# A change to a kernel

A Trainium2 kernel in raw Bass. Each change is traced through the code before it is run; then its result is given, and at the end why.

## The inputs

From the reference program:

~~~python
kernel_name = 'mk_xattn_ffn_d2_seqx_r8_ca89b7'
~~~

The reference program's inputs, by name, type and shape:

~~~text
x: float32 [64, 128, 128]
fside_BxSxS_0: float32 [64, 128, 128]
ctx_1024: float32 [64, 120, 128]
L0_xattn_Wq: float32 [128, 128]
L0_xattn_bq: float32 [128]
L0_xattn_Wk: float32 [128, 128]
L0_xattn_bk: float32 [128]
L0_xattn_Wv: float32 [128, 128]
L0_xattn_bv: float32 [128]
L0_xattn_Wp: float32 [128, 128]
L0_xattn_bp: float32 [128]
L0_ffn_wqkv: float32 [24, 128]
L0_ffn_w1: float32 [8, 704, 128]
L0_ffn_w2: float32 [8, 128, 352]
L1_xattn_W_q: float32 [128, 128]
L1_xattn_b_q: float32 [128]
L1_xattn_W_k: float32 [128, 128]
L1_xattn_b_k: float32 [128]
L1_xattn_W_v: float32 [128, 128]
L1_xattn_b_v: float32 [128]
L1_xattn_W_o: float32 [128, 128]
L1_xattn_b_o: float32 [128]
L1_ffn_Wg: float32 [8, 128]
L1_ffn_bg: float32 [8]
L1_ffn_W1: float32 [8, 64, 128]
L1_ffn_W2: float32 [8, 128, 64]
~~~

## The kernel

This version passes the check below. Parts that the changes do not touch are left out, as marked.

~~~python
import concourse.bass as bass
from concourse import mybir
from contextlib import ExitStack, contextmanager
import numpy as np
F32 = mybir.dt.float32
BF16 = mybir.dt.bfloat16
I32 = mybir.dt.int32
ACT = mybir.ActivationFunctionType
ALU = mybir.AluOpType
AX = mybir.AxisListType
B, S, D = 64, 128, 128
H, DH = 16, 8
SC = 120
E = 8
GB = 4
# ... lines 16 to 36 left out
        self.pair, self.par = pair, par
# ... lines 38 to 46 left out
def wait(eng, sem, value):
    if isinstance(value, int) and value <= 0:
        return
    eng.wait_ge(sem, value)
def wait_apart(eng, sem, value, passed):
    if isinstance(value, int):
        return wait(eng, sem, value)
    eng.wait_ge(sem, value)
    eng.sem_inc(passed, 1)
# ... lines 56 to 63 left out
def attention_layer(nc, x_in, x_out, side, ctx_in, layer, consts, route, ys=None):
    first = layer == 0
# ... lines 66 to 70 left out
    MT_PER_B = H // HPB
    MT_PER_U = MT_PER_B // 2
# ... lines 73 to 123 left out
    def job_done(gj, name, b=0):
        k = [j[2:] for j in jobs].index((name, b))
        return job_no(gj + -job_group(*jobs[k]), k) + 1 if gj.exists else 0
    with ExitStack() as c:
# ... lines 128 to 131 left out
        x_t = two(lambda p: sb(f"x{p}", [S, GB, D]))
# ... lines 133 to 135 left out
        stats = sb("stats", [S, GB, 6])
        mv = sb("mv", [S, GB, 2])
# ... lines 138 to 158 left out
        out_t = two(lambda p: sb(f"out{p}", [S, GB, D]))
        if not first:
            base_t = two(lambda p: sb(f"base{p}", [S, GB, D]))
            y_t = two(lambda p: sb(f"y{p}", [S, GB, TOP, D]))
            slot = two(lambda p: sb(f"slot{p}", [S, GB, TOP], mybir.dt.uint32))
# ... lines 164 to 175 left out
        if not first:
            gathered, x2_stored = two(lambda p: sem(f"gathered{p}")), two(lambda p: sem(f"x2_stored{p}"))
            slot_ready, gate_ready, first_added, summed = (sem(n) for n in ("slot_ready", "gate_ready", "first_added", "summed"))
# ... lines 179 to 181 left out
        aggregated, rstd_ready, normed = sem("aggregated"), sem("rstd_ready"), sem("normed")
        stats_ready, eps_added = sem("stats_ready"), sem("eps_added")
        misc_filled, misc_emptied = sem("misc_filled"), sem("misc_emptied")
# ... lines 185 to 187 left out
        passed = sem("passed")
# ... lines 189 to 199 left out
        def jobs_at(g, u, place, engines_jobs=None):
            return [(k, j) for k, j in enumerate(jobs) if j[:2] == (u, place) and job_runs(g, j)
                    and (engines_jobs is None or j[2] in engines_jobs)]
        if first:
            rt = Router(nc, c, route, sem, out_t, misc, passed, misc_filled, misc_emptied, job_done)
# ... lines 205 to 208 left out
        def _(sp):
            def step(g):
                p, g1, g2, g3, g4, gm = g.par, g + 1, g + 2, g + 3, g + 4, g + -1
# ... lines 212 to 245 left out
                if g2.exists:
# ... lines 247 to 252 left out
                    def load_k(b):
                        sp.dma_start(
                            k_st[p][0:TERM_ROWS, b].rearrange("r h s -> r (h s)"),
                            k_scr[p, b].rearrange("a (d h) s -> (a d) (h s)", d=DH).unsqueeze(0)
                            .to_broadcast([NPART, NPART * DH, H * NK])).then_inc(st_loaded[p][b], 16)
# ... lines 258 to 265 left out
                    for b in range(GB):
# ... lines 267 to 269 left out
                        for a in range(NPART):
                            rows = slice(a * NPART * DH, (a + 1) * NPART * DH)
                            sp.dma_start(
                                q_st[p][rows, b].rearrange("r h s -> r (h s)"),
                                q_scr[p, b, a].rearrange("(d h) s -> d (h s)", d=DH).unsqueeze(0)
                                .to_broadcast([NPART, DH, H * S])).then_inc(st_loaded[p][b], 16)
# ... lines 276 to 279 left out
        def _(pool):
            def split(src, parts, done, links):
                r = rem[:, :, 0:src.shape[-1]]
                nc.gpsimd.tensor_tensor(r, src, parts[:, :, 0], ALU.subtract).then_inc(split_step, 1)
# ... lines 284 to 286 left out
                nc.gpsimd.tensor_tensor(parts[:, :, 2], r, parts[:, :, 1], ALU.subtract).then_inc(done, 1)
# ... lines 288 to 291 left out
            def step(g):
                g1, g2, g3 = g + 1, g + 2, g + 3
                if g1.exists and first:
                    wait_apart(pool, pv_done, (g1.n - 1) * UPS, passed)
                    wait_apart(pool, ctx_loaded[g1.par], (g1.pair + 1) * 16, passed)
# ... lines 297 to 299 left out
                if g2.exists:
                    wait_apart(pool, q_split, g2.n, passed)
                    wait_apart(pool, misc_emptied, job_done(g2, "CX" if first else "KP"), passed)
                    split(kf[:], k_parts, k_split, g2.n * 4)
                if g3.exists:
                    wait_apart(pool, aggregated, g3.n + 1, passed)
                    nc.gpsimd.tensor_scalar(rstd[:], mv[:, :, 1], EPS, None, ALU.add).then_inc(eps_added, 1)
                    wait_apart(pool, eps_added, g3.n + 1, passed)
                    nc.gpsimd.tensor_tensor(rstd[:], rstd[:], half_neg[:], ALU.pow).then_inc(rstd_ready, 1)
                if g2.exists:
                    wait_apart(pool, misc_emptied, job_done(g2, "QP"), passed)
                    wait_apart(pool, k_split, g2.n + 1, passed)
                    split(qf[:], q_parts, q_split, g2.n * 4 + 2)
                if g.exists:
                    wait_apart(pool, res_loaded[g.par], (g.pair + 1) * 16, passed)
                    r = res_t[g.par]
                    nc.gpsimd.tensor_tensor(r[:], r[:], bo_bc[:].unsqueeze(1).to_broadcast([S, GB, D]),
                                            ALU.add).then_inc(res_ready, 1)
                if not first and (g + 4).exists:
                    g4 = g + 4
                    wait_apart(pool, slot_ready, g4.n + 1, passed)
                    wait_apart(pool, summed, g4.n - 1, passed)
# ... lines 322 to 336 left out
        def _(act):
            def evac(g, k, job):
                _, _, name, b = job
                gj = g + job_group(*job)
                act.wait_ge(misc_filled, job_no(g, k) + 1)
                n0 = KEYS[0]
                by_batch = lambda n: misc[:, 0:GB * n].rearrange("r (b s) -> r b s", b=GB)
                if name == "FT":
                    ins = nc.scalar.copy(srcT[gj.par][:], by_batch(n0))
                elif name == "QP":
                    wait(act, q_split, gj.n)
                    wait(act, q_written, gj.n * 16)
                    for dst in (qf[:], q_parts[:, :, 0]):
                        ins = nc.scalar.activation(dst, by_batch(S), ACT.Identity, bias=bq[:], scale=float(DH) ** -0.5)
                elif name == "KP":
                    wait(act, k_split, gj.n)
                    wait(act, k_written, gj.n * 16)
                    for dst in (kf[:, :, 0:n0], k_parts[:, :, 0, 0:n0]):
                        ins = nc.scalar.activation(dst, by_batch(n0), ACT.Identity, bias=bk[:], scale=1.0)
                elif name == "CX":
                    wait(act, k_split, gj.n)
                    wait(act, k_written, gj.n * 16)
                    for dst in (kf[:, :, S:], k_parts[:, :, 0, S:]):
                        ins = nc.scalar.copy(dst, by_batch(SC))
                elif name == "MT":
                    pr = b // 2
                    if (gj + -1).exists:
                        act.wait_ge(shift_loaded[(gj + -1).par][pr], ((gj + -1).pair + 1) * 32)
                    ins = nc.scalar.copy(mT[pr][:], misc_bf)
                elif name in ("RX", "RQ", "RC"):
                    ins = rt.take(act, gj, name)
                ins.then_inc(misc_emptied, 1)
            def send_shifts(gj, pr):
                act.wait_ge(misc_emptied, job_done(gj, "MT", 2 * pr))
# ... lines 371 to 373 left out
            def order_context(g2):
                act.wait_ge(ctx_loaded[g2.par], (g2.pair + 1) * 16)
                wait(act, misc_filled, job_done(g2 + -1, "CX"))
# ... lines 377 to 380 left out
            def fetch_route(g4):
                cell = lambda t: t[:, g4.n] if isinstance(g4.pair, int) else t[:, bass.ds(g4.n, 1)][:, 0]
                wait_apart(act, gathered[g4.par], g4.pair * GB * TOP * 16, passed)
                nc.scalar.copy(slot[g4.par][:].bitcast(F32), cell(route.slots_all).bitcast(F32)).then_inc(slot_ready, 1)
                wait_apart(act, summed, g4.n - 1, passed)
                nc.scalar.copy(gate[g4.par][:], cell(route.gates_all)).then_inc(gate_ready, 1)
            def exponent(g, u, t):
                act.wait_ge(sc_filled, sc_no(g, u, t) + 1)
                wait(act, pv_done, g.n * UPS + u - 1)
                nc.scalar.activation(p_t[t][u % 2][:], ps_sc[(u * NT + t) % 2][0:KEYS[t], :],
                                     ACT.Exp).then_inc(sc_read, 1)
            def step(g):
                for u in range(UPS):
                    for place in range(3):
                        for k, j in jobs_at(g, u, place, ON_ACT):
                            evac(g, k, j)
                        if place < NT and g.exists:
                            exponent(g, u, place)
                        if first and (u, place) == (0, 1) and (g + 2).exists:
# ... lines 400 to 406 stand in the diff
                        if (u, place) == (1, 0) and g.exists:
                            send_shifts(g, 1)
                        if (u, place) == (5, 0) and (g + 1).exists:
                            send_shifts(g + 1, 0)
                    gp, up = prev_unit(g, u)
                    if u % 2 == 0 and gp.exists:
                        act.wait_ge(pv_done, gp.n * UPS + up + 1)
                        wait(act, recip_ready, gp.n * GB + up // 2)
                        nc.scalar.copy(o_sb[:], ps_o[:]).then_inc(o_read, 1)
            run_steps(act, step, LAST_STEP)
        @block.vector
        def _(dve):
            for p in range(2):
                nc.vector.memset(q_st[p][64:SHIFT_ROW].rearrange("r b h s -> r (b h s)").bitcast(I32), 0).then_inc(q_cleared, 1)
# ... lines 421 to 423 left out
            def evac(g, k, job):
                _, _, name, b = job
                gj = g + job_group(*job)
                dve.wait_ge(misc_filled, job_no(g, k) + 1)
                if name == "XT":
                    nc.vector.tensor_copy(xnT[:], misc[:]).then_inc(misc_emptied, 1)
                elif name == "VP":
                    n = KEYS[0]
                    wait(dve, pv_done, (gj.n - 1) * UPS)
                    nc.vector.tensor_tensor(
                        v_t[0][gj.par][:, :, :, 0:DH],
                        misc[0:n, :].rearrange("s (b h d) -> s b h d", b=GB, d=DH),
                        bv_bc[0:n].rearrange("s (h d) -> s h d", d=DH).unsqueeze(1).to_broadcast([n, GB, H, DH]),
                        ALU.add).then_inc(misc_emptied, 1)
                elif name == "OB":
                    o_v = misc[:].rearrange("q (h c) -> q h c", c=32)
                    nc.vector.reciprocal(rden[:], o_v[:, :, DH]).then_inc(recip_ready, 1)
                    dve.wait_ge(recip_ready, gj.n * GB + b + 1)
                    nc.vector.tensor_tensor(att[:, b], o_v[:, :, 0:DH], rden[:].unsqueeze(2).to_broadcast([S, H, DH]),
                                            ALU.mult).then_inc(misc_emptied, 1)
                elif name == "AT":
                    nc.vector.tensor_copy(attT[:], misc[:]).then_inc(misc_emptied, 1)
                elif name == "OP":
                    dve.wait_ge(res_ready, gj.n + 1)
# ... lines 448 to 485 stand in the diff
                nc.vector.tensor_reduce(neg_max[:, b, kk * HPB:(kk + 1) * HPB], v, AX.X, ALU.max,
                                        negate=True).then_inc(max_read, 1)
            def shift_parts(g1, pr):
                dve.wait_ge(max_read, mx_no(g1, 2 * pr + 1, MT_PER_B - 1) + 1)
                wait(dve, misc_filled, job_done(g1 + -1, "MT", 2 * pr))
                mp, m = m_parts[pr], neg_max[:, 2 * pr:2 * pr + 2]
# ... lines 492 to 524 stand in the diff
            mm = nc.tensor.matmul
            def fill(g, k, job):
                _, _, name, b = job
                gj = g + job_group(*job)
                if name in ("RX", "RQ", "RC"):
                    wait(pe, misc_emptied, job_no(g, k))
                    rt.fill(pe, gj, name).then_inc(misc_filled, 1)
                    return
                if name == "MT":
                    wait_apart(pe, m_ready, gj.n * 2 + b // 2 + 1, passed)
                    wait_apart(pe, misc_emptied, job_no(g, k), passed)
                else:
                    wait(pe, misc_emptied, job_no(g, k))
                if name == "XT":
                    pe.wait_ge(normed, gj.n + 1)
                    for j in range(GB):
                        last = nc.tensor.transpose(misc[:, j * S:(j + 1) * S], xn[:, j], ident[:])
                elif name == "QP":
                    last = mm(misc[:], wq[:], xnT[:], start=True, stop=True)
                elif name == "FT":
                    n = KEYS[0]
                    if first:
                        pe.wait_ge(side_loaded[gj.par], (gj.pair + 1) * 16)
                    else:
                        pe.wait_ge(ctx_loaded[gj.par], (gj.pair + 1) * 16)
# ... lines 550 to 575 left out
                last.then_inc(misc_filled, 1)
            def scores(g, u, t):
                b, hf, p = u // 2, u % 2, g.par
                i = sc_no(g, u, t)
                if t == 0 and hf == 0 and b % 2 == 0:
                    pe.wait_ge(shift_loaded[p][b // 2], (g.pair + 1) * 32)
                wait(pe, sc_read, i - 1)
# ... lines 583 to 589 left out
            def max_tile(g, b, k):
                p = g.par
                i = mx_no(g, b, k)
                if k == 0:
                    pe.wait_ge(st_loaded[p][b], (g.pair + 1) * 16 * (NPART + 1))
                wait(pe, max_read, i - 1)
# ... lines 596 to 600 left out
            def weighted_values(g, u, quarter):
                b, hf, p = u // 2, u % 2, g.par
                if u == 0 and quarter == 0:
                    pe.wait_ge(misc_emptied, job_done(g, "VP"))
# ... lines 605 to 632 left out
def diagonal(nc, pool, t, cleared, done):
    nc.gpsimd.memset(t[:], 0.0).then_inc(cleared, 1)
    pool.wait_ge(cleared, 1)
    nc.gpsimd.affine_select(out=t[:], in_=t[:], compare_op=ALU.not_equal, fill=1.0, base=0,
                            pattern=[[-1, t.shape[-1]]], channel_multiplier=1).then_inc(done, 1)
def attention_consts(nc, c, weights, layer):
    Wq, bq_d, Wk, bk_d, Wv, bv_d, Wo, bo_d = weights
    first = layer == 0
# ... lines 641 to 646 left out
    with ExitStack() as p:
# ... lines 648 to 651 left out
        loaded, cleared, made, turned, done = (sem(n) for n in
# ... lines 653 to 655 left out
        def _(sp):
# ... lines 657 to 662 left out
            for t, w in ((bv_bc, bv_d), (bo_bc, bo_d)):
                sp.dma_start(t[:], w.unsqueeze(0).to_broadcast([S, D])).then_inc(loaded, 16)
# ... lines 665 to 669 left out
        def _(pe):
            pe.wait_ge(loaded, 16 * 22)
            pe.wait_ge(made, 1)
# ... lines 673 to 677 left out
        def _(dve):
            dve.wait_ge(loaded, 16 * 22)
            dve.wait_ge(made, 1)
# ... lines 681 to 691 left out
            last.then_inc(done, 1)
            dve.wait_ge(done, 1)
# ... lines 694 to 696 left out
TOP = 2
# ... lines 698 to 710 left out
class Router:
    def __init__(self, nc, c, route, sem, out_t, misc, passed, misc_filled, misc_emptied, job_done):
        self.nc, self.route = nc, route
        self.out_t, self.misc, self.passed = out_t, misc, passed
        self.misc_filled, self.misc_emptied, self.job_done = misc_filled, misc_emptied, job_done
        sb = lambda name, shape, dt=F32: c.enter_context(nc.sbuf_tensor("R_" + name, shape, dt))
        two = lambda f: [f(0), f(1)]
        self.stats, self.mv, self.rstd = sb("stats", [S, GB, 6]), sb("mv", [S, GB, 2]), sb("rstd", [S, GB])
        self.xn = two(lambda p: sb(f"xn{p}", [S, GB, D]))
        self.xnT, self.qkv = sb("xnT", [D, GB * S]), sb("qkv", [S, GB, 3 * E])
        self.products = sb("products", [S, GB, E, E])
        self.exps = sb("exps", [S, GB, E, E])
        self.max, self.sum, self.weighted, self.logits = (sb(n, [S, GB, E]) for n in ("max", "sum", "weighted", "logits"))
        self.top, self.top_i = sb("top", [S, GB, 8]), sb("top_i", [S, GB, 8], mybir.dt.uint32)
        self.idx_f, self.gap, self.e2 = sb("idx_f", [S, GB, TOP]), sb("gap", [S, GB]), sb("e2", [S, GB])
        self.den, self.g0 = sb("den", [S, GB]), sb("g0", [S, GB])
        self.picked, self.picked_pos = sb("picked", [S, GB, TOP, E]), sb("picked_pos", [S, GB, TOP, E])
        self.hits = sb("hits", [S, GB, E], BF16)
        self.ranks, self.pos = sb("ranks", [S, GB + 1, E]), sb("pos", [S, GB, E])
        self.slot_f = sb("slot_f", [S, GB, TOP])
        self.slot = two(lambda p: sb(f"slot{p}", [S, GB, TOP], mybir.dt.uint32))
        (self.stats_ready, self.aggregated, self.eps_added, self.rstd_ready, self.normed, self.shifted, self.exp_ready,
         self.gap_ready, self.e2_ready, self.hits_ready, self.slot_ready, self.order) = (sem("R_" + n) for n in (
# ... lines 734 to 813 stand in the diff
        if name == "RQ":
            return self.nc.scalar.copy(self.qkv[:].rearrange("s b e -> s (b e)"), self.misc[:, 0:GB * 3 * E])
        return self.nc.scalar.copy(self.ranks[:].rearrange("s b e -> s (b e)"), self.misc[:, 0:(GB + 1) * E])
    def exponents(self, act, g):
        act.wait_ge(self.shifted, g.n + 1)
        self.nc.scalar.activation(self.exps[:], self.products[:], ACT.Exp).then_inc(self.exp_ready, 1)
    def gap_exponent(self, act, g):
        act.wait_ge(self.gap_ready, g.n + 1)
        self.nc.scalar.activation(self.e2[:], self.gap[:], ACT.Exp).then_inc(self.e2_ready, 1)
    def fill(self, pe, g, name):
        mm = self.nc.tensor.matmul
        if name == "RX":
            pe.wait_ge(self.normed, g.n + 1)
            for b in range(GB):
                last = self.nc.tensor.transpose(self.misc[:, b * S:(b + 1) * S], self.xn[g.par][:, b], self.route.ident[:])
        elif name == "RQ":
            for b in range(GB):
                last = mm(self.misc[:, b * 3 * E:(b + 1) * 3 * E], self.xnT[:, b * S:(b + 1) * S], self.route.wT[:],
                          start=True, stop=True)
        else:
            pe.wait_ge(self.hits_ready, g.n + 1)
            hits = self.hits[:].rearrange("s b e -> s (b e)")
            for b in range(GB + 1):
                for earlier in range(b):
                    last = mm(self.misc[:, b * E:(b + 1) * E], self.route.ones[:], hits[:, earlier * E:(earlier + 1) * E],
                              start=(earlier == 0), stop=(b == GB and earlier == b - 1))
                if b < GB:
                    last = mm(self.misc[:, b * E:(b + 1) * E], self.route.before[:], hits[:, b * E:(b + 1) * E],
                              start=(b == 0), stop=True)
        return last
    def deviation(self, pool, g):
        wait_apart(pool, self.aggregated, g.n + 1, self.passed)
        self.nc.gpsimd.tensor_scalar(self.rstd[:], self.mv[:, :, 1], EPS, None, ALU.add).then_inc(self.eps_added, 1)
        wait_apart(pool, self.eps_added, g.n + 1, self.passed)
        self.nc.gpsimd.tensor_tensor(self.rstd[:], self.rstd[:], self.route.half_neg[:], ALU.pow).then_inc(self.rstd_ready, 1)
    def scatter(self, pool, g):
        wait_apart(pool, self.slot_ready, g.n + 1, self.passed)
        for b in range(GB):
            for k in range(TOP):
                self.nc.gpsimd.indirect_dma_start(
                    out=self.route.xs, out_offset=bass.IndirectOffsetOnAxis(ap=self.slot[g.par][:, b, k:k + 1], axis=0),
                    in_=self.xn[g.par][:, b], in_offset=None).then_inc(self.scattered[g.par], 16)
    def scattering_done(self, pool):
# ... lines 857 to 865 stand in the diff
        sb = lambda name, shape, dt=F32: c.enter_context(nc.sbuf_tensor("route_" + name, shape, dt))
        self.xs = xs
        self.gates_all, self.slots_f = sb("gates_all", [S, NG, GB, TOP]), sb("slots_f", [S, NG * GB * TOP])
        self.count, self.region0 = sb("count", [S, E]), sb("region0", [S, E])
        self.iota_e, self.iota_ei = sb("iota_e", [S, E]), sb("iota_ei", [S, E], I32)
        self.slots_all = sb("slots_all", [S, NG, GB, TOP], mybir.dt.uint32)
        self.tile_row, self.tile_expert = sb("tile_row", [1, TILES], I32), sb("tile_expert", [1, TILES], I32)
def router_consts(nc, c, wqkv, route, ident, half_neg):
    sb = lambda name, shape, dt=F32: c.enter_context(nc.sbuf_tensor("RC_" + name, shape, dt))
    route.ident, route.half_neg = ident, half_neg
    route.before, route.ones, route.wT = sb("before", [128, 128], BF16), sb("ones", [128, 128], BF16), sb("wT", [D, 3 * E])
    with ExitStack() as p:
        w_raw = p.enter_context(nc.sbuf_tensor("RC_w_raw", [3 * E, D], F32))
        ps = p.enter_context(nc.psum_tensor("RC_ps", [D, 3 * E], F32))
        sem = p.enter_context(phase_semaphores(nc, "RC_"))
        w_loaded, w_turned, made = sem("w_loaded"), sem("w_turned"), sem("made")
# ... lines 882 to 894 left out
        def _(pool):
            n = [0]
            def done(ins):
                n[0] += 1
                ins.then_inc(made, 1)
                pool.wait_ge(made, n[0])
# ... lines 901 to 907 left out
def expert_tiles(nc, ys, w1, w2, route):
    xs, tile_row, tile_expert = route.xs, route.tile_row, route.tile_expert
    NB1 = E * 2 * F // 128
    with ExitStack() as c:
# ... lines 912 to 918 left out
        NX = 4
        x_t = [sb(f"x{i}", [S, D]) for i in range(NX)]
# ... lines 921 to 935 left out
        order, ends_ready, table_ready, zeroed, iotas_made = (sem(n) for n in ("order", "ends_ready", "table_ready", "zeroed", "iotas_made"))
        loaded, cleared, made = sem("loaded"), sem("cleared"), sem("made")
# ... lines 938 to 942 left out
        passed = sem("passed")
# ... lines 944 to 964 left out
        def _(sp):
# ... lines 966 to 974 left out
            for e in range(E):
                row = sp.value_load(end_row[0:1, e:e + 1], min_val=e * REGION, max_val=e * REGION + TOKENS)
                sp.dma_start(xs[bass.ds(row, S)], zeros[:]).then_inc(zeroed, 16)
            sp.wait_ge(zeroed, 2 * E * 16)
            sp.wait_ge(table_ready, 1)
            def step(t, i, turn):
                tl, tll = t + 3, (i + 3) % U
                if has(tl):
                    wait_apart(sp, x_turned, tl - U + 1, passed)
                    r = row_of(sp, tl)
                    sp.dma_start(x_t[tll][:], xs[bass.ds(r, S)]).then_inc(x_loaded[tll], 16)
            run(sp, step)
        @block.gpsimd
        def _(pool):
# ... lines 989 to 994 left out
            def step(t, i, turn):
                ts, si = t - 3, (i - 3) % U
                if has(ts):
                    wait_apart(pool, y_ready, ts + 1, passed)
                    pool.dma_start(ys[ts * S:(ts + 1) * S] if isinstance(ts, int) else ys[bass.ds(ts * S, S)], y_t[si][:]).then_inc(y_stored[si], 16)
# ... lines 1000 to 1003 left out
        def _(pe):
            pe.wait_ge(loaded, 16 * 5)
            pe.wait_ge(made, 1)
            for j in range(NB1 // 4):
                wait(pe, w_copied, j - 1)
# ... lines 1009 to 1011 left out
            for e in range(E):
                n = NB1 // 4 + e
                wait(pe, w_copied, n - 1)
# ... lines 1015 to 1076 left out
        def _(dve):
            v = nc.vector
            count, region0, slots_f, slots_all = route.count, route.region0, route.slots_f, route.slots_all
            links = [0]
            def link(ins):
                links[0] += 1
                ins.then_inc(order, 1)
                dve.wait_ge(order, links[0])
# ... lines 1085 to 1128 left out
def adapter_layer(nc, x3, out, Wg, bg, W1, W2):
    x_v, o_v = (t.rearrange("(n b) s d -> n s b d", b=GB) for t in (x3, out))
    with ExitStack() as c:
# ... lines 1132 to 1136 left out
        iota_e, iota_ei = sb("iota_e", [S, E]), sb("iota_ei", [S, E], I32)
# ... lines 1138 to 1140 left out
        x_t = two(lambda p: sb(f"x{p}", [S, GB, D]))
        res_t = two(lambda p: sb(f"res{p}", [S, GB, D]))
        stats, mv, rstd, xn = sb("stats", [S, GB, 6]), sb("mv", [S, GB, 2]), sb("rstd", [S, GB]), sb("xn", [S, GB, D])
        xnT = two(lambda p: sb(f"xnT{p}", [D, GB, S]))
        lg, top = sb("lg", [S, GB, E]), sb("top", [S, GB, 8])
        top_i, idx_f = sb("top_i", [S, GB, 8], mybir.dt.uint32), sb("idx_f", [S, GB, TOP])
        diff, e2, den, gates = sb("diff", [S, GB]), sb("e2", [S, GB]), sb("den", [S, GB]), sb("gates", [S, GB, TOP])
# ... lines 1148 to 1151 left out
        out_t = two(lambda p: sb(f"out{p}", [S, GB, D]))
        ps_x, ps_l, ps_y = pb("ps_x", [D, GB, S]), pb("ps_l", [S, GB, E]), pb("ps_y", [S, 512])
        ps_h, ps_t = two(lambda p: pb(f"ps_h{p}", [S, 512])), two(lambda p: pb(f"ps_t{p}", [128, 512]))
        loaded, cleared, made = sem("loaded"), sem("cleared"), sem("made")
        w_turned, w_copied, passed, order = sem("w_turned"), sem("w_copied"), sem("passed"), sem("order")
# ... lines 1157 to 1161 left out
        ORDER = 10
# ... lines 1163 to 1167 left out
        def _(sp):
# ... lines 1169 to 1172 left out
            def step(g):
                g3, gm = g + 3, g + -1
# ... lines 1175 to 1281 left out
        def _(dve):
# ... lines 1283 to 1288 left out
            def step(g):
                g1, g2 = g + 1, g + 2
                links = [0]
                def link(ins):
                    links[0] += 1
                    ins.then_inc(order, 1)
                    wait_apart(dve, order, g1.n * ORDER + links[0], passed)
                for b in range(GB):
# ... lines 1297 to 1311 left out
                    if b == 1 and g1.exists:
# ... lines 1313 to 1322 left out
                        picks = [S, GB, TOP, E]
# ... lines 1324 to 1349 left out
def encoder(nc, a, out):
    x1, x3 = (nc.dram_tensor(n, (B, S, D), F32, kind="Internal").ap() for n in ("x1", "x3"))
    xs = nc.dram_tensor("routed_in", (ROUTED_ROWS, D), F32, kind="Internal").ap()
    ys = nc.dram_tensor("routed_out", (TILES * S, D), F32, kind="Internal").ap()
    with ExitStack() as c:
        route = Route(nc, c, xs)
# ... lines 1356 to 1381 left out
~~~

## The check

Each version is built for the chip and then run in the instruction-level simulator with its race detector on. The run must end, and the outputs must be finite and agree with the reference within bounds. A version can fail by a data race, a semaphore race, a deadlock, NaN or inf, wrong values, a read of memory that it has not written, or a refusal by the build. The simulator fills memory that was never written with NaN and refuses most reads of bytes that still belong to an earlier tile. The race detector takes semaphore waits and drains, with what follows from them, as order. Queue order serves between TensorE's matmuls and transposes, except in the row-tile case below; on another engine it does not order a compute instruction's write after an earlier compute instruction's read, whatever the distance. It also counts as data races, when nothing orders them, two engines on one PSUM bank and 32-partition quadrant, reads included; two matmuls from different row tiles of one tiling mode into one bank and quadrant; and two Pool instructions in which different Q7 cores both read or both write the same 16 partitions, the cores being counted from each operand's start partition. A wait on an engine's compute instruction covers its earlier compute instructions. Most reads of SBUF or PSUM bytes last written under another tensor's name are refused, padding included.

## Change 1, to the kernel above

~~~diff
--- before.py
+++ after.py
@@ -400,7 +400,7 @@
                             order_context(g + 2)
                         if first and (u, place) == (0, 0) and (g + -2).exists:
                             rt.exponents(act, g + -2)
-                        if first and (u, place) == (2, 0) and (g + -2).exists:
+                        if first and (u, place) == (3, 0) and (g + -2).exists:
                             rt.gap_exponent(act, g + -2)
                         if not first and (u, place) == (2, 0) and (g + 4).exists:
                             fetch_route(g + 4)
@@ -448,38 +448,50 @@
                     wait(dve, stored[gj.par], gj.pair * 16)
                     nc.vector.tensor_tensor(out_t[gj.par][:].rearrange("s b d -> s (b d)"), misc[:],
                                             res_t[gj.par][:].rearrange("s b d -> s (b d)"), ALU.add).then_inc(misc_emptied, 1)
-            def add_expert(g3, k):
-                q = g3.par
-                if k == 0:
+            def add_expert(g3, part):
+                q, (k, half) = g3.par, divmod(part, 2)
+                if part == 0:
                     wait_apart(dve, x_loaded[q], (g3.pair + 1) * 16, passed)
                     wait_apart(dve, gathered[q], (g3.pair + 1) * GB * TOP * 16, passed)
                     wait_apart(dve, gate_ready, g3.n + 1, passed)
-                else:
+                if part == 2:
                     wait_apart(dve, first_added, g3.n + 1, passed)
                     wait_apart(dve, x2_stored[q], g3.pair * 16, passed)
-                for b in range(GB):
+                for b in range(2 * half, 2 * half + 2):
                     last = nc.vector.scalar_tensor_tensor(
                         (x_t[q] if k else part_sum)[:, b], y_t[q][:, b, k], gate[q][:, b, k:k + 1],
                         (part_sum if k else base_t[q])[:, b], ALU.mult, ALU.add)
-                last.then_inc(summed if k else first_added, 1)
-            def statistics(g3):
-                if first:
+                if half == 1:
+                    last.then_inc(summed if k else first_added, 1)
+            def statistics(g3, part):
+                if part == 0 and first:
                     dve.wait_ge(x_loaded[g3.par], (g3.pair + 1) * 16)
+                elif part == 0:
+                    wait_apart(dve, summed, g3.n + 1, passed)
+                if part < 2:
+                    for b in range(2 * part, 2 * part + 2):
+                        nc.vector.bn_stats(stats[:, b], x_t[g3.par][:, b]).then_inc(stats_ready, 1)
                 else:
-                    wait_apart(dve, summed, g3.n + 1, passed)
-                for b in range(GB):
-                    nc.vector.bn_stats(stats[:, b], x_t[g3.par][:, b]).then_inc(stats_ready, 1)
-                wait_apart(dve, stats_ready, (g3.n + 1) * GB, passed)
-                for b in range(GB):
-                    last = nc.vector.bn_aggr(mv[:, b], stats[:, b])
-                last.then_inc(aggregated, 1)
-            def normalise(g3):
-                dve.wait_ge(rstd_ready, g3.n + 1)
-                wait(dve, misc_filled, job_done(g3 + -1, "XT"))
-                for b in range(GB):
+                    wait_apart(dve, stats_ready, (g3.n + 1) * GB, passed)
+                    for b in range(GB):
+                        last = nc.vector.bn_aggr(mv[:, b], stats[:, b])
+                    last.then_inc(aggregated, 1)
+            def normalise(g3, part):
+                if part == 0:
+                    dve.wait_ge(rstd_ready, g3.n + 1)
+                    wait(dve, misc_filled, job_done(g3 + -1, "XT"))
+                for b in range(2 * part, 2 * part + 2):
                     last = nc.vector.tensor_scalar(xn[:, b], x_t[g3.par][:, b], mv[:, b, 0:1], rstd[:, b:b + 1],
                                                    ALU.subtract, ALU.mult)
-                last.then_inc(normed, 1)
+                if part == 1:
+                    last.then_inc(normed, 1)
+            if first:
+                INPUT_STAGES = {(1, 2): (statistics, 0), (1, 3): (statistics, 1), (2, 0): (statistics, 2),
+                                (5, 3): (normalise, 0), (6, 0): (normalise, 1)}
+            else:
+                INPUT_STAGES = {(0, 0): (add_expert, 0), (0, 1): (add_expert, 1), (1, 0): (add_expert, 2),
+                                (1, 1): (add_expert, 3), (2, 0): (statistics, 0), (2, 1): (statistics, 1),
+                                (3, 0): (statistics, 2), (6, 0): (normalise, 0), (6, 1): (normalise, 1)}
             def row_maxima(g1, b, kk):
                 dve.wait_ge(max_filled, mx_no(g1, b, kk) + 1)
                 v = ps_mx[kk % 2][:, 0:HPB * NK].rearrange("q (h s) -> q h s", h=HPB)
@@ -492,33 +504,27 @@
                 nc.vector.tensor_copy(mp[:, 0], m).then_inc(m_first, 1)
                 dve.wait_ge(m_first, g1.n * 2 + pr + 1)
                 nc.vector.tensor_tensor(mp[:, 1], m, mp[:, 0], ALU.subtract).then_inc(m_ready, 1)
-            def route_stage(g, u, half):
-                late, early = ROUTE_STAGES.get((u, half), (None, None))
-                if early and (g + -1).exists:
-                    early(rt, dve, g + -1)
-                if late and (g + -2).exists:
-                    late(rt, dve, g + -2)
+            def between(g, u, k):
+                if (u, k) in INPUT_STAGES and (g + 3).exists:
+                    stage, part = INPUT_STAGES[u, k]
+                    stage(g + 3, part)
+                if first and (u, k) in ROUTE_STAGES:
+                    behind, stage, part = ROUTE_STAGES[u, k]
+                    if (g + -behind).exists:
+                        stage(rt, dve, g + -behind, part)
             def step(g):
-                g1, g3 = g + 1, g + 3
+                g1 = g + 1
                 for u in range(UPS):
-                    if u == 7 and g3.exists:
-                        normalise(g3)
                     for what, i in UNIT:
                         if what == "job":
                             for k, j in jobs_at(g, u, i, ON_DVE):
                                 evac(g, k, j)
-                        elif what == "max" and g1.exists:
-                            row_maxima(g1, u // 2, (u % 2) * MT_PER_U + i)
-                        if first and (what, i) == ("max", 1):
-                            route_stage(g, u, 0)
+                        elif what == "max":
+                            if g1.exists:
+                                row_maxima(g1, u // 2, (u % 2) * MT_PER_U + i)
+                            between(g, u, i)
                     if u % 4 == 3 and g1.exists:
                         shift_parts(g1, u // 4)
-                    if not first and u < TOP and g3.exists:
-                        add_expert(g3, u)
-                    if u == 2 and g3.exists:
-                        statistics(g3)
-                    if first:
-                        route_stage(g, u, 1)
             run_steps(dve, step, LAST_STEP)
         @block.tensor
         def _(pe):
@@ -734,80 +740,107 @@
              "stats_ready", "aggregated", "eps_added", "rstd_ready", "normed", "shifted", "exp_ready", "gap_ready",
              "e2_ready", "hits_ready", "slot_ready", "order"))
         self.scattered = two(lambda p: sem(f"R_scattered{p}"))
-    LINKS = {"products": 0, "weigh": 2, "logits": 3, "pick": 6, "slots": 9}
-    ORDER = 12
-    def linker(self, dve, g, stage):
-        done = [self.LINKS[stage]]
-        def link(ins):
-            done[0] += 1
-            ins.then_inc(self.order, 1)
-            wait_apart(dve, self.order, g.n * self.ORDER + done[0], self.passed)
-        return link
-    def statistics(self, dve, g):
-        wait_apart(dve, self.misc_emptied, self.job_done(g, "OP"), self.passed)
-        for b in range(GB):
-            self.nc.vector.bn_stats(self.stats[:, b], self.out_t[g.par][:, b]).then_inc(self.stats_ready, 1)
-        wait_apart(dve, self.stats_ready, (g.n + 1) * GB, self.passed)
-        for b in range(GB):
-            last = self.nc.vector.bn_aggr(self.mv[:, b], self.stats[:, b])
-        last.then_inc(self.aggregated, 1)
-    def normalise(self, dve, g):
-        wait_apart(dve, self.rstd_ready, g.n + 1, self.passed)
-        wait_apart(dve, self.scattered[g.par], g.pair * GB * TOP * 16, self.passed)
-        for b in range(GB):
+    CHAIN = ("products", "max", "weighted", "reciprocals", "logits", "top", "top_index", "index", "picked",
+             "pos", "picked_pos", "slots")
+    def made(self, ins):
+        ins.then_inc(self.order, 1)
+    def after(self, dve, g, result):
+        wait_apart(dve, self.order, g.n * len(self.CHAIN) + self.CHAIN.index(result) + 1, self.passed)
+    def statistics(self, dve, g, part):
+        if part == 0:
+            wait_apart(dve, self.misc_emptied, self.job_done(g, "OP"), self.passed)
+        if part < 2:
+            for b in range(2 * part, 2 * part + 2):
+                self.nc.vector.bn_stats(self.stats[:, b], self.out_t[g.par][:, b]).then_inc(self.stats_ready, 1)
+        else:
+            wait_apart(dve, self.stats_ready, (g.n + 1) * GB, self.passed)
+            for b in range(GB):
+                last = self.nc.vector.bn_aggr(self.mv[:, b], self.stats[:, b])
+            last.then_inc(self.aggregated, 1)
+    def normalise(self, dve, g, part):
+        if part == 0:
+            wait_apart(dve, self.rstd_ready, g.n + 1, self.passed)
+            wait_apart(dve, self.scattered[g.par], g.pair * GB * TOP * 16, self.passed)
+        for b in range(2 * part, 2 * part + 2):
             last = self.nc.vector.tensor_scalar(self.xn[g.par][:, b], self.out_t[g.par][:, b], self.mv[:, b, 0:1],
                                                 self.rstd[:, b:b + 1], ALU.subtract, ALU.mult)
-        last.then_inc(self.normed, 1)
-    def form_products(self, dve, g):
-        v, link = self.nc.vector, self.linker(dve, g, "products")
-        full = [S, GB, E, E]
-        q, k = self.qkv[:, :, 0:E], self.qkv[:, :, E:2 * E]
-        wait_apart(dve, self.misc_emptied, self.job_done(g, "RQ"), self.passed)
-        link(v.tensor_tensor(self.products[:], q.unsqueeze(3).to_broadcast(full), k.unsqueeze(2).to_broadcast(full), ALU.mult))
-        link(v.tensor_reduce(self.max[:], self.products[:], AX.X, ALU.max))
-        v.tensor_tensor(self.products[:], self.products[:], self.max[:].unsqueeze(3).to_broadcast(full),
-                        ALU.subtract).then_inc(self.shifted, 1)
-    def weigh(self, dve, g):
-        v, link = self.nc.vector, self.linker(dve, g, "weigh")
-        full = [S, GB, E, E]
-        wait_apart(dve, self.exp_ready, g.n + 1, self.passed)
-        v.tensor_reduce(self.sum[:], self.exps[:], AX.X, ALU.add)
-        link(v.tensor_tensor(self.products[:], self.exps[:], self.qkv[:, :, 2 * E:].unsqueeze(2).to_broadcast(full), ALU.mult))
-    def form_logits(self, dve, g):
-        v, link = self.nc.vector, self.linker(dve, g, "logits")
-        v.tensor_reduce(self.weighted[:], self.products[:], AX.X, ALU.add)
-        link(v.reciprocal(self.sum[:], self.sum[:]))
-        link(v.tensor_tensor(self.logits[:], self.weighted[:], self.sum[:], ALU.mult))
-        for b in range(GB):
-            last = v.max(self.top[:, b], self.logits[:, b])
-        link(last)
-    def pick(self, dve, g):
-        v, link = self.nc.vector, self.linker(dve, g, "pick")
-        v.tensor_tensor(self.gap[:], self.top[:, :, 1], self.top[:, :, 0], ALU.subtract).then_inc(self.gap_ready, 1)
-        for b in range(GB):
-            last = v.max_index(self.top_i[:, b], self.top[:, b], self.logits[:, b])
-        link(last)
-        link(v.tensor_copy(self.idx_f[:], self.top_i[:, :, 0:TOP]))
-        picks = [S, GB, TOP, E]
-        link(v.tensor_tensor(self.picked[:], self.route.iota_e[:].unsqueeze(1).unsqueeze(1).to_broadcast(picks),
-                             self.idx_f[:].unsqueeze(3).to_broadcast(picks), ALU.is_equal))
-        v.tensor_tensor(self.hits[:], self.picked[:, :, 0], self.picked[:, :, 1], ALU.add).then_inc(self.hits_ready, 1)
-    def form_slots(self, dve, g):
-        v, link = self.nc.vector, self.linker(dve, g, "slots")
-        picks = [S, GB, TOP, E]
-        wait_apart(dve, self.e2_ready, g.n + 1, self.passed)
-        v.tensor_scalar(self.den[:], self.e2[:], 1.0, None, ALU.add)
-        wait_apart(dve, self.misc_emptied, self.job_done(g, "RC"), self.passed)
-        link(v.tensor_tensor(self.pos[:], self.ranks[:, 0:GB], self.route.count[:].unsqueeze(1).to_broadcast([S, GB, E]), ALU.add))
-        v.reciprocal(self.g0[:], self.den[:])
-        link(v.tensor_tensor(self.picked_pos[:], self.picked[:], self.pos[:].unsqueeze(2).to_broadcast(picks), ALU.mult))
-        v.tensor_tensor(self.route.count[:], self.route.count[:], self.ranks[:, GB], ALU.add)
-        link(v.tensor_reduce(self.slot_f[:], self.picked_pos[:], AX.X, ALU.add))
-        v.tensor_copy(self.slot[g.par][:], self.slot_f[:]).then_inc(self.slot_ready, 1)
-        gates = self.route.gates_all[:, bass.ds(g.n, 1)] if not isinstance(g.pair, int) else self.route.gates_all[:, g.n:g.n + 1]
-        v.tensor_copy(gates[:, 0, :, 0], self.g0[:])
-        v.tensor_tensor(gates[:, 0, :, 1], self.e2[:], self.g0[:], ALU.mult)
-        v.tensor_copy(self.route.slots_f[:, bass.ds(g.n * (GB * TOP), GB * TOP)], self.slot_f[:].rearrange("s b k -> s (b k)"))
+        if part == 1:
+            last.then_inc(self.normed, 1)
+    def form_products(self, dve, g, part):
+        v, full = self.nc.vector, [S, GB, E, E]
+        if part == 0:
+            q, k = self.qkv[:, :, 0:E], self.qkv[:, :, E:2 * E]
+            wait_apart(dve, self.misc_emptied, self.job_done(g, "RQ"), self.passed)
+            self.made(v.tensor_tensor(self.products[:], q.unsqueeze(3).to_broadcast(full),
+                                      k.unsqueeze(2).to_broadcast(full), ALU.mult))
+        elif part == 1:
+            self.after(dve, g, "products")
+            self.made(v.tensor_reduce(self.max[:], self.products[:], AX.X, ALU.max))
+        else:
+            self.after(dve, g, "max")
+            v.tensor_tensor(self.products[:], self.products[:], self.max[:].unsqueeze(3).to_broadcast(full),
+                            ALU.subtract).then_inc(self.shifted, 1)
+    def weigh(self, dve, g, part):
+        v, full = self.nc.vector, [S, GB, E, E]
+        if part == 0:
+            wait_apart(dve, self.exp_ready, g.n + 1, self.passed)
+            v.tensor_reduce(self.sum[:], self.exps[:], AX.X, ALU.add)
+        else:
+            self.made(v.tensor_tensor(self.products[:], self.exps[:], self.qkv[:, :, 2 * E:].unsqueeze(2).to_broadcast(full), ALU.mult))
+    def form_logits(self, dve, g, part):
+        v = self.nc.vector
+        if part == 0:
+            self.after(dve, g, "weighted")
+            v.tensor_reduce(self.weighted[:], self.products[:], AX.X, ALU.add)
+            self.made(v.reciprocal(self.sum[:], self.sum[:]))
+        elif part == 1:
+            self.after(dve, g, "reciprocals")
+            self.made(v.tensor_tensor(self.logits[:], self.weighted[:], self.sum[:], ALU.mult))
+        else:
+            self.after(dve, g, "logits")
+            for b in range(GB):
+                last = v.max(self.top[:, b], self.logits[:, b])
+            self.made(last)
+    def pick(self, dve, g, part):
+        v, picks = self.nc.vector, [S, GB, TOP, E]
+        if part == 0:
+            self.after(dve, g, "top")
+            v.tensor_tensor(self.gap[:], self.top[:, :, 1], self.top[:, :, 0], ALU.subtract).then_inc(self.gap_ready, 1)
+            for b in range(GB):
+                last = v.max_index(self.top_i[:, b], self.top[:, b], self.logits[:, b])
+            self.made(last)
+        elif part == 1:
+            self.after(dve, g, "top_index")
+            self.made(v.tensor_copy(self.idx_f[:], self.top_i[:, :, 0:TOP]))
+            self.after(dve, g, "index")
+            self.made(v.tensor_tensor(self.picked[:], self.route.iota_e[:].unsqueeze(1).unsqueeze(1).to_broadcast(picks),
+                                      self.idx_f[:].unsqueeze(3).to_broadcast(picks), ALU.is_equal))
+        else:
+            self.after(dve, g, "picked")
+            v.tensor_tensor(self.hits[:], self.picked[:, :, 0], self.picked[:, :, 1], ALU.add).then_inc(self.hits_ready, 1)
+    def form_slots(self, dve, g, part):
+        v, picks = self.nc.vector, [S, GB, TOP, E]
+        if part == 0:
+            wait_apart(dve, self.e2_ready, g.n + 1, self.passed)
+            v.tensor_scalar(self.den[:], self.e2[:], 1.0, None, ALU.add)
+            wait_apart(dve, self.misc_emptied, self.job_done(g, "RC"), self.passed)
+            self.made(v.tensor_tensor(self.pos[:], self.ranks[:, 0:GB],
+                                      self.route.count[:].unsqueeze(1).to_broadcast([S, GB, E]), ALU.add))
+        elif part == 1:
+            self.after(dve, g, "pos")
+            v.tensor_tensor(self.route.count[:], self.route.count[:], self.ranks[:, GB], ALU.add)
+            v.reciprocal(self.g0[:], self.den[:])
+            self.made(v.tensor_tensor(self.picked_pos[:], self.picked[:], self.pos[:].unsqueeze(2).to_broadcast(picks), ALU.mult))
+        elif part == 2:
+            self.after(dve, g, "picked_pos")
+            self.made(v.tensor_reduce(self.slot_f[:], self.picked_pos[:], AX.X, ALU.add))
+        else:
+            self.after(dve, g, "slots")
+            v.tensor_copy(self.slot[g.par][:], self.slot_f[:]).then_inc(self.slot_ready, 1)
+            gates = self.route.gates_all[:, bass.ds(g.n, 1)] if not isinstance(g.pair, int) else self.route.gates_all[:, g.n:g.n + 1]
+            v.tensor_copy(gates[:, 0, :, 0], self.g0[:])
+            v.tensor_tensor(gates[:, 0, :, 1], self.e2[:], self.g0[:], ALU.mult)
+            v.tensor_copy(self.route.slots_f[:, bass.ds(g.n * (GB * TOP), GB * TOP)], self.slot_f[:].rearrange("s b k -> s (b k)"))
     def take(self, act, g, name):
         if name == "RX":
             return self.nc.scalar.copy(self.xnT[:], self.misc[:])
@@ -857,9 +890,14 @@
         for p in range(2):
             pool.wait_ge(self.scattered[p], NG // 2 * GB * TOP * 16)
 ROUTE_STAGES = {
-    (0, 1): (Router.weigh, None), (1, 0): (Router.form_logits, None), (1, 1): (Router.pick, None),
-    (4, 0): (Router.form_slots, None),
-    (3, 1): (None, Router.statistics), (5, 0): (None, Router.normalise), (7, 1): (None, Router.form_products),
+    (0, 1): (2, Router.weigh, 0), (0, 2): (2, Router.weigh, 1),
+    (0, 3): (2, Router.form_logits, 0), (1, 0): (2, Router.form_logits, 1), (1, 1): (2, Router.form_logits, 2),
+    (2, 1): (2, Router.pick, 0), (2, 2): (2, Router.pick, 1), (2, 3): (2, Router.pick, 2),
+    (3, 1): (1, Router.statistics, 0), (3, 2): (1, Router.statistics, 1), (3, 3): (1, Router.statistics, 2),
+    (4, 0): (2, Router.form_slots, 0), (4, 1): (2, Router.form_slots, 1), (4, 2): (2, Router.form_slots, 2),
+    (4, 3): (2, Router.form_slots, 3),
+    (5, 1): (1, Router.normalise, 0), (5, 2): (1, Router.normalise, 1),
+    (7, 0): (1, Router.form_products, 0), (7, 1): (1, Router.form_products, 1), (7, 2): (1, Router.form_products, 2),
 }
 class Route:
     def __init__(self, nc, c, xs):
~~~

### Trace

1. The diff, hunk by hunk.
 - ACT: `rt.gap_exponent` moves from (2,0) to (3,0). It touches `gap`, `e2`, `gap_ready` and `e2_ready`.
 - `add_expert` becomes four parts over `part_sum`, `x_t`, `first_added` and `summed`. `statistics` becomes three parts over `stats`, `mv`, `stats_ready` and `aggregated`. `normalise` becomes two parts over `xn` and `normed`. `INPUT_STAGES` places them.
 - `route_stage` becomes `between`, called after each `("max", i)`. The old calls after the unit are gone.
 - Router: `linker` gives way to `made`/`after` with `CHAIN`, on semaphore `order`. The stages are split, and the `count` update moves ahead of `picked_pos`.
 - `ROUTE_STAGES` is rekeyed to (unit, max index), with 1 or 2 groups behind.

2. Does each key get a call? `between(g, u, i)` runs only for `max` entries. The row `ps_mx[kk % 2][:, 0:HPB * NK]` holds at most 512 fp32 in a bank. With S + SC = 248 keys in the first layer, two heads fit: 16/2 = 8 tiles per batch, 4 per unit, so i = 0..3. The first layer's tables use k = 0..3. The second layer's table uses only k = 0 and 1, which suits fewer tiles per unit. `between` stands outside `if g1.exists`, so prologue and epilogue steps still run the stages. `UNIT` itself is left out.

3. `order` count. The `made` calls in program order are products, max, weighted, reciprocals, logits, top, top_index, index, picked, pos, picked_pos, slots: 12 per group, the same as `CHAIN` and the old `ORDER = 12`. Group 0 waits for 1..12, group 1 for 13..24 and group 15, the last, for 181..192. In step g, group g-2 makes its entries 3..12 in units 0 to 4, and only then does group g-1 make entries 1 and 2 in unit 7. Groups therefore do not interleave. Each `made` is followed by its own `after` before the next `made`, and DVE is the only incrementer. No semaphore race here.

4. Deferred waits in the router, as read-after-write. `sum` is written in weigh 0 with no increment, and its reciprocal reads it after `after("weighted")`. The weighted product is issued later than the reduction, and a wait on it covers the earlier instruction. `weighted` and the inverted `sum` are read after "reciprocals". `den` is read after "pos". `g0`, written before `picked_pos`, is read after "slots". Each read stands behind a wait.

5. Write-after-read in the router. Weigh 1 overwrites `products`, which ACT read; weigh 0 waited `exp_ready`. Form_products 0 overwrites `products` after the reduction that read it, and "reciprocals" covered that. The new `sum` is written one step after "logits" covered its reader. `count`: `pos` reads it, then `self.after(dve, g, "pos")`, then the in-place add. The move ahead of `picked_pos` harms nothing, since `picked_pos` reads `picked` and `pos` only. `slot_f` is read by the last two copies, and the next group's chain waits cover them before it is rewritten.

6. Cross-engine write-after-read. Could ACT's RQ copy of group g-1 overwrite `qkv` while weigh 1 of g-2, now at (0,2), reads it? RX needs `normed` of g-1, incremented by DVE at (5,2), after weigh 1; RQ follows RX. Ordered. `ranks`: the next RC fill needs the next `hits_ready`, a later DVE increment than the `count` add. `e2`: ACT's next write waits for `gap_ready`, later than the gates that read `e2`. `hits`: its PE reader is covered by the RC wait in form_slots 0.

7. Can `gap_exponent` hang? Pick 0 increments `gap_ready` at (2,1), ACT waits at (3,0), and DVE needs `e2_ready` at (4,0). The order of stages is monotone. Leaving ACT at (2,0) would have put it before the producer, so the move goes with the split.

8. Input stages, second layer. For group n: part 0 waits the loads and `gate_ready`; part 1 (k=0, half=1) increments `first_added`; part 2 waits `first_added >= n+1`; part 3 increments `summed`. `part_sum` is complete before either half of k=1 reads it. Statistics 0 at (2,0) waits `summed`, made at (1,1). `gate_ready` for g+3 came from `fetch_route` in the previous step. `stats_ready` still gains 4 per group, and the aggregation waits (n+1)*4.

9. First-layer `normalise(g+3)` moves up from the start of unit 7 to (5,3). It needs `rstd_ready` and the XT fill of g+2. The Pool program issues the rstd of g+3 after waiting for CX of g+2, and then waits for QP of g+2. Lines 297 to 299 fall under the `g1` block, so the router's `deviation` is most likely in 322 to 336, behind both. The old router `normalise` at unit 5 after max 1 already needed that deviation, so CX and QP of g+2, hence XT of g+2, came before that point. (5,3) is later. This argument leans on an unprinted position. `aggregated` now arrives at (2,0), earlier than before. The second layer's move to (6,0) lacks such a chain, and its job positions are left out.

10. Router stages that move against the misc jobs. `statistics` goes from the end of unit 3 to (3,1) and waits for DVE's own OP job; an OP job later in unit 3 would hang DVE on itself. `hits_ready` moves from the end of unit 1 to (2,3); an RC fill early in unit 2 would hold PE short of the max tiles DVE needs. `form_products` goes from the end of unit 7 to (7,0) and waits for RQ. `normed` slips from max 1 to max 2 of unit 5. The job table is in lines 73 to 123, left out. Printed constraints leave room: RC must lie between the old pick (unit 1) and old slots (unit 4), and unit 3 would satisfy both schedules. No printed line shows a cycle.

11. Correction to step 7's scope: the Pool side matters too. `slot_ready` moves from max 1 of unit 4 to (4,3). If `scatter` precedes `deviation` on Pool, DVE still reaches (4,3) before asking for `rstd_ready` at (5,1). `aggregated` comes at (3,3), before either. That closes in both orders.

12. Operands are the same tensors in the same instructions, with `range(2 * part, 2 * part + 2)` covering b = 0..3 exactly once. No buffer is added. `made` and `after` collide with no printed Router attribute; `v.max` is the engine's, apart from the tensor `self.max`.

13. Weighing. Data order and semaphore counts close on printed lines. What remains is a possible deadlock from stages moved relative to unseen job positions, above all RC against `hits_ready`, OP against statistics and RQ against form_products. The riskiest access is the early `count` update, closed by `self.after(dve, g, "pos")`. The forecast is a pass, with deadlock as the alternative.

Verdict before the run: it passes the check (chance of passing: 71 in 100).

### Result

The version passed the check.

## Why change 1 passed

A near version failed with a data race:

~~~text
RaceCondition: Single-core race (core 0)
READ(R_den) without proper synchronization with prior op WRITE(R_den) which is DVE instruction #281, but this READ is only synchronized with DVE instructions through #280.
Prior Instruction I-3134 : DVE TensorScalarPtr wait:S[L0_R_e2_ready]>=1 out=[dt.float32@R_den_set:[[4, 128], [1, 4]]] in=[dt.float32@R_e2_set:[[4, 128], [1, 4]], 1] op0=AluOpType.add reverse0=False op1=AluOpType.bypass reverse1=False apply_transpose=False is_tensor_scalar_addr=False is_scalar_tensor_tensor=False is_tensor_tensor_scan=False negate_second_output=False 
[cut]
~~~

From that version to this one:

~~~diff
--- before.py
+++ after.py
@@ -822,9 +822,9 @@
         v, picks = self.nc.vector, [S, GB, TOP, E]
         if part == 0:
+            wait_apart(dve, self.e2_ready, g.n + 1, self.passed)
+            v.tensor_scalar(self.den[:], self.e2[:], 1.0, None, ALU.add)
             wait_apart(dve, self.misc_emptied, self.job_done(g, "RC"), self.passed)
             self.made(v.tensor_tensor(self.pos[:], self.ranks[:, 0:GB],
                                       self.route.count[:].unsqueeze(1).to_broadcast([S, GB, E]), ALU.add))
-            wait_apart(dve, self.e2_ready, g.n + 1, self.passed)
-            v.tensor_scalar(self.den[:], self.e2[:], 1.0, None, ALU.add)
         elif part == 1:
             self.after(dve, g, "pos")
~~~

The easiest place to break is `self.den`. Its writer `v.tensor_scalar(self.den[:], ...)` carries no increment of its own. Its reader `v.reciprocal(self.g0[:], self.den[:])` sits in the next part, behind `self.after(dve, g, "pos")`. That wait is met by the increment on the `pos` instruction.

By the check's text, a wait on an engine's compute instruction covers its earlier compute instructions. The passing version issues `den` first and `self.made(v.tensor_tensor(self.pos[:], ...))` second, so the wait reaches `den` too. The near version issued `den` after `pos`. The message says so: the read of `R_den` is synchronized through #280, while the write is #281, one past the instruction waited for. That #280 is `pos` is likely, since the message does not name it.

The deciding rule comes from the check and the message. The Trainium skill's VectorE page agrees that the DRAIN does not make a same-engine read after write safe without a semaphore or an intervening op. It does not settle whether this particular pair would go stale on a chip; not run.

Three other results without an increment follow the same pattern: `sum` is issued before "weighted", `weighted` before "reciprocals", and `g0` before "picked_pos", each read only after a wait on that or a later entry.

The trace in hindsight. The forecast was right. One detail of step 5 is false: `slot_f` is read by the first copy of form_slots part 3 (into `self.slot`) and the last (into `slots_f`), not by the last two, since the copy into `gates` reads `g0`; the conclusion stands, because both readers are issued before the next group's `made` instructions, whose increments its chain waits wait for. Recounted: 12 chain entries, 181 to 192 for group 15, entries 3 to 12 in units 0 to 4. Step 4 decided it with "`den` is read after "pos"", but it did not state that `den` is issued before `pos`, the fact that the near version lacks. Step 13 ranked the `count` update as riskiest instead. Step 2 inferred the tile count without the `UNIT` line, and steps 9 and 10 leaned on left-out Pool and job positions. The pass settles their deadlock doubts for the checked build: OP before router statistics, RC against `hits_ready`, RQ before `form_products`, and the second layer's `normalise` at (6,0).

To carry over. When a linked chain on VectorE is split into stages that rely on one counting semaphore, check that each instruction without its own increment is issued before the instruction whose increment its reader waits for.
